# A change to a kernel

A Trainium2 kernel in raw Bass. Each change is traced through the code before it is run; then its result is given, and at the end why.

## The kernel

This version passes the check below. Parts that the changes do not touch are left out, as marked.

~~~python
from contextlib import ExitStack
import concourse.bass as bass
from concourse import mybir
ALU = mybir.AluOpType
ACT = mybir.ActivationFunctionType
F32 = mybir.dt.float32
F32R = mybir.dt.float32r
I32 = mybir.dt.int32
P = 128
T = 4
GROUP = P * T
EPS = 1e-5
NOWHERE = 1 << 28
RING = 32
LEAD = 6
PHASES = 6
BEHIND, AHEAD = 12, 5
class Counter:
    def __init__(self, sem, step=1):
        self.sem, self.step, self.base = sem, step, 0
# ... lines 21 to 24 left out
class Program:
    def __init__(self, nc, ctx, n_nodes, n_edges):
        self.nc, self.ctx, self.N, self.E = nc, ctx, n_nodes, n_edges
        self.groups = -(-n_nodes // GROUP)
        self.etiles = -(-n_edges // P)
        self.slots = self.groups * T
        self.names = {}
        self.stage = "all"
    def counter(self, name, step=1):
        if name not in self.names:
            self.names[name] = Counter(self.ctx.enter_context(self.nc.semaphore(name)), step)
        return self.names[name]
    def sb(self, ctx, name, shape, dt=F32):
        return ctx.enter_context(self.nc.sbuf_tensor(f"{name}_{self.stage}", shape, dt))
    def ps(self, ctx, name, shape=(P, 512), dt=F32):
        return ctx.enter_context(self.nc.psum_tensor(f"{name}_{self.stage}", list(shape), dt))
def constants(pr):
    nc = pr.nc
    c = pr.ctx
    pr.ident = pr.sb(c, "ident", [P, P])
    pr.ones = pr.sb(c, "ones", [1, P])
    pr.one_col = pr.sb(c, "one_col", [P, 1])
    pr.two_rows = pr.sb(c, "two_rows", [P, P], F32R)
    s_zero, s_ident, s_ones = pr.counter("ident_zeroed"), pr.counter("ident_ready"), pr.counter("ones_ready")
    with nc.Block() as block:
        @block.gpsimd
        def _(pool):
            pool.memset(pr.ident[:, :], 0.0).then_inc(s_zero.sem, 1)
            pool.memset(pr.ones[:, :], 1.0).then_inc(s_ones.sem, 1)
            pool.wait_ge(s_zero.sem, 1)
            pool.affine_select(out=pr.ident[:, :], in_=pr.ident[:, :], compare_op=ALU.not_equal, fill=1.0,
# ... lines 56 to 62 stand in the diff
    C += -C % 8
    full = E // C
    rest = E - full * C
    rows_full, rest_q = E // P, E % P
    J2 = 2 * pr.groups
    pr.t_src = pr.sb(pr.ctx, "t_src", [P, J2], I32)
    pr.t_out = pr.sb(pr.ctx, "t_out", [P, J2], I32)
    pr.t_dst = pr.sb(pr.ctx, "t_dst", [P, J2])
    pr.t_rec = pr.sb(pr.ctx, "t_rec", [P, J2])
    rec_dram = nc.dram_tensor("rec_scratch", [P * C], F32, kind="Internal").ap()
    assert 2 * pr.groups >= J + 1, "two edge tiles a group, and one to spare"
# ... lines 74 to 79 stand in the diff
        d_prev = pr.sb(c, "d_prev", [P, C], I32)
        d_next = pr.sb(c, "d_next", [P, C], I32)
        pos = pr.sb(c, "pos", [P, C])
        flag = pr.sb(c, "flag", [P, C])
        first = pr.sb(c, "first", [P, C])
        last = pr.sb(c, "last", [P, C])
        key = pr.sb(c, "key", [P, C])
        rows = pr.sb(c, "rows", [1, 4 * P])
        carry = pr.sb(c, "carry", [P, 2])
        r_src = pr.sb(c, "r_src", [P, RB, P], I32)
        r_dst = pr.sb(c, "r_dst", [P, RB, P], I32)
        r_srcf = pr.sb(c, "r_srcf", [P, RB, P])
        r_dstf = pr.sb(c, "r_dstf", [P, RB, P])
        r_rec = pr.sb(c, "r_rec", [P, RB, P])
        r_end = pr.sb(c, "r_end", [P, RB, P])
# ... lines 95 to 100 stand in the diff
        block = c.enter_context(nc.Block())
        @block.gpsimd
        def _(pool):
# ... lines 104 to 132 stand in the diff
            for b in range(RB):
                n = min(P, J - b * P)
# ... lines 135 to 140 stand in the diff
            def step(ins, k):
                ins.then_inc(s_v.sem, 1)
# ... lines 143 to 151 stand in the diff
            step(v.tensor_tensor(key[:, :], flag[:, :], pos[:, :], ALU.mult), 2)
            step(v.tensor_tensor_scan(first[:, :], key[:, :], key[:, :], 0.0, ALU.max, ALU.max), 3)
            step(v.tensor_tensor(flag[:, :], d_here[:, :], d_next[:, :], ALU.is_equal), 4)
            step(v.scalar_tensor_tensor(out=key[:, :], in0=flag[:, :], scalar=float(1 << 20),
                                        in1=pos[:, :], op0=ALU.mult, op1=ALU.add), 5)
            step(v.tensor_tensor_scan(last[:, ::-1], key[:, ::-1], key[:, ::-1], float(1 << 22),
                                      ALU.min, ALU.min), 6)
            v.wait_ge(s_pe.sem, 2)
            step(v.tensor_copy(rows[:, 0:2 * P], pc[0:1, 0:2 * P]), 7)
            step(v.tensor_tensor_scan(rows[:, 2 * P:3 * P], rows[:, 0:P], rows[:, 0:P], 0.0,
                                      ALU.max, ALU.max), 8)
            step(v.tensor_tensor_scan(rows[:, 4 * P - 1:3 * P - 1:-1], rows[:, 2 * P - 1:P - 1:-1],
# ... lines 164 to 166 left out
            step(v.tensor_scalar(rows[:, P:2 * P], rows[:, P:2 * P], float(1 << 22), None, ALU.add), 12)
            step(v.tensor_copy(rows[:, P:2 * P - 1], rows[:, 3 * P + 1:4 * P]), 13)
            v.wait_ge(s_pe.sem, 4)
            step(v.tensor_copy(carry[:, :], pc[:, 2 * P:2 * P + 2]), 14)
            step(v.tensor_scalar(first[:, :], first[:, :], carry[:, 0:1], None, ALU.max), 15)
            step(v.tensor_scalar(last[:, :], last[:, :], carry[:, 1:2], None, ALU.min), 16)
            step(v.scalar_tensor_tensor(out=flag[:, :], in0=last[:, :], scalar=1.0, in1=first[:, :],
                                        op0=ALU.add, op1=ALU.subtract), 17)
            step(v.tensor_scalar(flag[:, :], flag[:, :], 1.0, None, ALU.max), 18)
            step(v.reciprocal(key[:, :], flag[:, :]), K_REC)
            step(v.tensor_copy(r_srcf[:, :, :], r_src[:, :, :]), 20)
            step(v.tensor_copy(r_dstf[:, :, :], r_dst[:, :, :]), 21)
            step(v.memset(r_end[:, :, :], 0.0), 22)
            step(v.tensor_tensor(r_end[:, :, 0:P - 1], r_dst[:, :, 0:P - 1], r_dst[:, :, 1:P],
# ... lines 181 to 186 stand in the diff
                step(v.tensor_copy(table[:, :], pt[bank][:, 0:J2]), 25 + n)
# ... lines 188 to 193 stand in the diff
            pe.wait_ge(s_v.sem, 13)
            for n in range(2):
                pe.matmul(pc[:, 2 * P + n:2 * P + n + 1], rows[:, n * P:(n + 1) * P], pr.ones[:, 0:1],
                          start=True, stop=True).then_inc(s_pe.sem, 1)
            pe.wait_ge(s_v.sem, 24)
            pe.wait_ge(s_rec.sem, 16 * (1 + RB))
            for bank, tile in enumerate((r_srcf, r_dstf, r_rec, r_out)):
                for b in range(RB):
                    n = min(P, J2 - b * P)
                    mm = pe.transpose(pt[bank][:, b * P:b * P + n], tile[0:n, b, :], pr.ident[0:n, 0:n])
            mm.then_inc(s_pe.sem, 1)
K_REC = 19
FIRSTS, EXTRAS = T, 3
WINDOWS = FIRSTS + EXTRAS
PLACES = WINDOWS + 1
def window_tables(pr):
    nc, J, G, S = pr.nc, pr.etiles, pr.groups, pr.slots
    WB = max(n for n in range(1, P + 1) if G % n == 0)
    B = G // WB
    RB = -(-2 * G // P)
# ... lines 214 to 219 left out
    pr.t_win2 = pr.sb(c0, "t_win", [P, G * WINDOWS])
    t_win = pr.t_win2[:, :].rearrange("p (g n) -> p g n", n=WINDOWS)
    pr.t_slot = pr.sb(c0, "t_slot", [1, G * PLACES], I32)
    pr.odd = pr.sb(c0, "odd", [1, 1], I32)
    pr.iota = pr.sb(c0, "iota", [P, P])
    with ExitStack() as c:
# ... lines 226 to 237 left out
        before = pr.sb(c, "w_before", [WB, B, T + 1])
# ... lines 239 to 245 left out
        at = pr.sb(c, "w_at", [WB, B, WINDOWS], I32)
# ... lines 247 to 251 left out
        s_i, s_v, s_pe = pr.counter("win_iota"), pr.counter("win_dve"), pr.counter("win_pe")
        s_d, s_g, s_s = pr.counter("win_dram", 16), pr.counter("win_got", 16), pr.counter("win_slots", 16)
        s_m, s_x = pr.counter("win_slot_mod"), pr.counter("win_banks")
        block = c.enter_context(nc.Block())
# ... lines 256 to 259 left out
        def _(pool):
            pool.iota(pr.iota[:, :], pattern=[[1, P]], base=0, channel_multiplier=0,
                      allow_small_or_imprecise_dtypes=True)
            pool.iota(turn[:, :, :, :], pattern=[[0, B], [1, EXTRAS], [0, T]], base=0, channel_multiplier=0,
                      allow_small_or_imprecise_dtypes=True)
            pool.iota(inner[:, :, :, :], pattern=[[0, B], [0, EXTRAS], [1, T]], base=0, channel_multiplier=0,
                      allow_small_or_imprecise_dtypes=True)
            pool.iota(tile[:, :, :], pattern=[[T * WB, B], [1, T]], base=0, channel_multiplier=T,
                      allow_small_or_imprecise_dtypes=True).then_inc(s_i.sem, 1)
            pool.wait_ge(s_v.sem, LAST)
            pool.wait_ge(s_d.sem, 16)
            for n in range(NW):
                pool.indirect_dma_start(got[:, n, :], None, dst_dram,
                                        bass.IndirectOffsetOnAxis(ap=at[:, n // WINDOWS, n % WINDOWS:n % WINDOWS + 1],
                                                                  axis=0),
                                        bounds_check=RB * P - 1, oob_is_err=False).then_inc(s_g.sem, 16)
        @block.sync
        def _(sp):
            sp.dma_start(dst_dram.rearrange("(b p) q -> p b q", p=P), pr.dst_rows[:, :, :]).then_inc(s_d.sem, 16)
            sp.wait_ge(s_m.sem, 2)
            sp.dma_start(slot_dram.rearrange("(b p) s -> p b s", p=WB), slot[:, :, :]).then_inc(s_s.sem, 16)
            sp.wait_ge(s_s.sem, 16)
            sp.dma_start(pr.t_slot[:, :], slot_dram.rearrange("(a i) s -> a (i s)", a=1)).then_inc(s_s.sem, 16)
            sp.wait_ge(s_s.sem, 32)
        @block.tensor
        def _(pe):
            for b in range(RB):
                n = min(P, J2 - b * P)
                mm = pe.matmul(p_first[0:WB, b * P:b * P + n], pr.dst_rows[0:n, b, 0:1].to_broadcast([n, WB]),
                               pr.ident[0:n, 0:n], start=True, stop=True)
            mm.then_inc(s_pe.sem, 1)
            pe.wait_ge(s_v.sem, LAST)
            pe.matmul(p_bad[0:1, 0:1], bad_sum[:, :], pr.one_col[0:WB, :], start=True, stop=True).then_inc(s_pe.sem, 1)
            pe.wait_ge(s_x.sem, NW)
            for n in range(NW):
                mm = pe.transpose(p_win[n // PER][:, (n % PER) * WB:(n % PER + 1) * WB], got[:, n, :],
                                  pr.ident[0:WB, 0:WB])
            mm.then_inc(s_pe.sem, 1)
        @block.vector
        def _(v):
            steps = []
            def step(ins):
                steps.append(ins)
                ins.then_inc(s_v.sem, 1)
# ... lines 304 to 314 left out
            v.wait_ge(s_pe.sem, 1)
# ... lines 316 to 353 left out
            for n in range(EXTRAS - 1):
                step(v.scalar_tensor_tensor(out=column_of[:, :, 0], in0=column_of[:, :, n + 1], scalar=float(T ** (n + 1)),
                                            in1=column_of[:, :, 0], op0=ALU.mult, op1=ALU.add))
            v.tensor_copy(slot[:, :, WINDOWS], column_of[:, :, 0]).then_inc(s_m.sem, 1)
            v.wait_ge(s_g.sem, 16 * NW)
            for n in range(NW):
                b, w = n // WINDOWS, n % WINDOWS
                v.tensor_scalar(got[:, n, :], got[:, n, :], base[:, b, w:w + 1], None,
                                ALU.subtract).then_inc(s_x.sem, 1)
            v.wait_ge(s_pe.sem, 3)
            v.tensor_copy(pr.odd[:, :], p_bad[0:1, 0:1])
# ... lines 365 to 457 stand in the diff
    if not isinstance(k, int) or k > 0:
        eng.wait_ge(counter.sem, counter.at(k))
class At:
    def __init__(self, off, reg=None):
        self.off, self.reg = off, reg
    def n(self, more=0, times=1):
        at = (self.off + more) * times
        return at if self.reg is None else self.reg * (PHASES * times) + at
    def slot(self, depth):
        return self.off % depth
    def turn(self, depth):
        at = self.off // depth
# ... lines 470 to 474 left out
def phased(pr, eng, step):
# ... lines 476 to 478 left out
    turns = (G - LEAD - PHASES) // PHASES
# ... lines 480 to 490 left out
def narrow_pass(pr, cv):
    nc, G = pr.nc, pr.groups
    kt, fo = cv["w"], P
# ... lines 494 to 502 left out
    C = 2 if split else 1
    with ExitStack() as c:
# ... lines 505 to 516 left out
        if norm:
# ... lines 518 to 523 left out
            shift = pr.sb(c, "m_shift", [P, 2, T])
            eps = pr.sb(c, "m_eps", [P, 1])
            held_v = pr.sb(c, "m_held_v", [P, 1])
        if flat is None:
            turned = [pr.ps(c, f"m_turned{i}") for i in range(2)]
# ... lines 529 to 542 left out
        block = c.enter_context(nc.Block())
# ... lines 544 to 558 left out
        def _(sp):
# ... lines 560 to 595 left out
        def _(pool):
# ... lines 597 to 605 left out
            def mix(g):
# ... lines 607 to 609 left out
                pool.tensor_tensor(total[:, s, :, :], total[:, s, :, :], res_in[:, s, :, :],
                                   ALU.add).then_inc(s_mixed.sem, 1)
            def add_bias(g):
                s = g.slot(2)
                wait(pool, res_here[s], g.turn(2) + 1)
                pool.tensor_tensor(res_in[:, s, :, :], res_in[:, s, :, :],
                                   cv["bias"][:, :].unsqueeze(1).to_broadcast([P, T, P]),
                                   ALU.add).then_inc(s_biased.sem, 1)
# ... lines 618 to 635 left out
        def _(pe):
# ... lines 637 to 655 left out
            def places(g):
                _, at = nc.values_load_multi_w_load_instructions(
# ... lines 658 to 665 left out
            def multiply(g, at, u):
# ... lines 667 to 682 left out
                for t in range(2 * u, 2 * u + 2):
                    to = product[s][:, t * C * fo:(t * C + 1) * fo]
# ... lines 685 to 724 left out
        def _(act):
            def take_numbers(p):
                act.activation(e_idx[:, p.slot(D), :], pr.t_src[:, bass.ds(p.n(0, 2), 2)],
                               ACT.Copy).then_inc(s_index.sem, 1)
# ... lines 729 to 733 left out
            def nodes_full(g):
                s = g.slot(2)
                for k in range(kt):
# ... lines 737 to 739 left out
                    act.activation(t_full[:, s, k, :], turned[(s * kt + k) % 2][:, :], FUNC).then_inc(s_full.sem, 1)
            def to_ring(p):
                wait(act, s_eproduct, p.n(1))
                for a in range(2):
                    at = (p.n(0, 2) + a) % RING
                    ins = act.activation(ring[:, bass.ds(at * (C * fo), fo)], e_product[:, a * fo:(a + 1) * fo],
                                         ACT.Copy, scale=pr.t_rec[:, bass.ds(p.n(0, 2) + a, 1)])
                ins.then_inc(s_ringhi.sem if split else s_ring.sem, 1)
            def low_part(g):
# ... lines 749 to 751 left out
                act.activation(part[:, s, :, :], halves(s)[:, :, 1, :], ACT.Copy).then_inc(s_part.sem, 1)
            def deviation(g):
                wait(act, s_meanvar, g.n(1))
                s = g.slot(2)
                act.activation(std[:, s, :], mean_var[:, s, :, 1], ACT.Sqrt, bias=eps[:, :]).then_inc(s_std.sem, 1)
            def normalise(g):
# ... lines 758 to 760 left out
                for t in range(T - shared):
                    if shared and t == T - shared - 1:
                        wait(act, s_rest, g.n(1))
                    ins = act.activation(rows_out[:, s, t, :], total[:, s, t, :], ACT.Identity,
                                         scale=rstd[:, s, t:t + 1], bias=shift[:, s, t:t + 1])
                ins.then_inc(s_normed.sem, 1)
# ... lines 767 to 799 left out
        def _(v):
# ... lines 801 to 807 left out
            def add_up(g):
# ... lines 809 to 811 left out
                if norm:
                    wait(v, s_normed, g.n(-1))
                    if split:
                        wait(v, s_part, g.n(1))
                        v.tensor_tensor(total[:, s, :, :], high, part[:, s, :, :], ALU.add).then_inc(s_sum.sem, 1)
                    else:
# ... lines 818 to 821 left out
                        v.tensor_tensor(total[:, s, :, :], high, res_in[:, s, :, :], ALU.add).then_inc(s_sum.sem, 1)
                else:
                    wait(v, stored[s], g.turn(2))
                    if split:
                        wait(v, s_part, g.n(1))
                        v.tensor_tensor(rows_out[:, s, :, :], high, part[:, s, :, :], ALU.add).then_inc(s_sum.sem, 1)
                    else:
                        v.tensor_tensor(rows_out[:, s, :, :], high,
                                        cv["bias"][:, :].unsqueeze(1).to_broadcast([P, T, fo]),
                                        ALU.add).then_inc(s_sum.sem, 1)
            def ring_low(p):
                wait(v, s_ringhi, p.n(1))
                for a in range(2):
                    at = ((p.n(0, 2) + a) % RING) * (C * fo)
                    ins = v.scalar_tensor_tensor(out=ring[:, bass.ds(at + fo, fo)],
# ... lines 837 to 841 left out
            def moments(g):
                s = g.slot(2)
                wait(v, s_total, g.n(1))
                for t in range(T):
                    ins = v.bn_stats(stats[:, s, t, :], total[:, s, t, :])
                ins.then_inc(s_stats.sem, 1)
            def aggregate(g):
# ... lines 849 to 851 left out
                for t in range(T):
                    ins = v.bn_aggr(mean_var[:, s, t, :], stats[:, s, t, :])
# ... lines 854 to 863 left out
            def normalise_rest(g):
# ... lines 865 to 867 left out
                for t in range(T - shared, T):
                    ins = v.tensor_scalar(rows_out[:, s, t, :], total[:, s, t, :], mean_var[:, s, t, 0:1],
# ... lines 870 to 941 left out
def wide_pass(pr, cv):
    nc, G = pr.nc, pr.groups
    kt, fo = cv["w"], cv["f_out"]
# ... lines 945 to 949 left out
    with ExitStack() as c:
# ... lines 951 to 961 left out
        turned = [pr.ps(c, f"f_turned{i}") for i in range(2)]
# ... lines 963 to 972 left out
        block = c.enter_context(nc.Block())
# ... lines 974 to 988 left out
        def _(sp):
            def load_rows(g):
                wait(sp, s_turned, g.n(-1, kt))
                sp.dma_start(rows_in[:, g.slot(2), :, :], view(h, g, kt * P)).then_inc(rows_here[g.slot(2)].sem, 16)
            def store(g):
                wait(sp, s_sum, g.n(1, U))
                if is_last(g):
                    wait(sp, stored[1 - g.slot(2)], G // 2)
                sp.dma_start(view(out, g, fo), rows_out[:, g.slot(2), :, :]).then_inc(stored[g.slot(2)].sem, 16)
            def step(g, p):
                if g is None:
                    if p.off < 3:
                        load_rows(p)
                    return
                if g.reg is not None or g.off + 3 < G:
                    load_rows(g.plus(3))
                if has(g, 1):
                    store(g.plus(-1))
            phased(pr, sp, step)
            store(At(G - 1))
            for s in range(2):
                wait(sp, stored[s], G // 2)
        @block.gpsimd
        def _(pool):
            bound = pool.to_reg(pr.N - 1)
            def mark():
                return pool.tensor_tensor(held[:, :], pr.ones[:, 0:1], pr.ones[:, 0:1], ALU.mult)
            def gather(p):
                s = p.slot(D)
                for a in range(2):
                    pool.indirect_dma_start(e_rows[:, s, a, :], None, h,
                                            bass.IndirectOffsetOnAxis(ap=e_idx[:, s, a:a + 1], axis=0),
                                            bounds_check=bound, oob_is_err=False).then_inc(gathered[s].sem, 16)
            def step(g, p):
                if p is not None and (p.reg is not None or p.off + D < G):
                    wait(pool, s_index, p.n(D + 1))
                    wait(pool, s_held, p.n(1))
                    mark().then_inc(s_held.sem, 1)
                    gather(p.plus(D))
            mark().then_inc(s_held.sem, 1)
            for p in range(D):
                wait(pool, s_index, p + 1)
                gather(At(p))
            phased(pr, pool, step)
        @block.tensor
        def _(pe):
# ... lines 1035 to 1063 left out
            def multiply(g, at, u):
# ... lines 1065 to 1084 left out
                if u == 1:
                    wait(pe, s_onehot, g.n(0, 2) + 2)
                    for n in range(FIRSTS, WINDOWS):
                        to = bank[:, bass.ds(at[n + EXTRAS] * fo, fo)]
# ... lines 1089 to 1092 left out
            def project(p):
# ... lines 1094 to 1096 left out
                for a in range(2):
                    to = e_product[:, a * fo:(a + 1) * fo]
# ... lines 1099 to 1122 left out
        def _(act):
# ... lines 1124 to 1138 left out
            def ring_hi(p):
                wait(act, s_eproduct, p.n(1))
                for a in range(2):
                    ins = act.activation(ring[:, bass.ds(place(p, a), fo)], e_product[:, a * fo:(a + 1) * fo],
# ... lines 1143 to 1160 left out
        def _(v):
# ... lines 1162 to 1182 left out
            def add_up(g, u):
# ... lines 1184 to 1188 left out
                frm = product[s][:, u * per * fo:(u + 1) * per * fo].rearrange("p (t f) -> p t f", f=fo)
                v.tensor_tensor(rows_out[:, s, here, :], frm, cv["bias"][:, :].unsqueeze(1).to_broadcast([P, per, fo]),
                                ALU.add).then_inc(s_sum.sem, 1)
            def ring_lo(p):
                wait(v, s_ringhi, p.n(1))
                for a in range(2):
                    ins = v.scalar_tensor_tensor(out=ring[:, bass.ds(place(p, a) + fo, fo)],
# ... lines 1196 to 1239 left out
def dense_pass(pr, cv):
    nc, G = pr.nc, pr.groups
    kt, fo = cv["w"], cv["f_out"]
    U = fo // P
    per = T // U
    h, out, res, relu = cv["h"], cv["out"], cv.get("res"), cv["relu"]
    with ExitStack() as c:
# ... lines 1247 to 1251 left out
        turned = [pr.ps(c, f"turned{i}") for i in range(2)]
        product = [pr.ps(c, f"product{i}") for i in range(4)]
        s_in = [pr.counter(f"rows_in{i}", 16) for i in range(2)]
        s_res = [pr.counter(f"res_in{i}", 16) for i in range(2)]
        s_t, s_hi, s_lo = pr.counter("turned_ready"), pr.counter("hi_ready"), pr.counter("lo_ready")
        s_mm, s_sum, s_out = pr.counter("product_ready"), pr.counter("biased"), pr.counter("rows_ready")
        s_st = [pr.counter(f"stored{i}", 16) for i in range(2)]
        block = c.enter_context(nc.Block())
# ... lines 1260 to 1273 left out
        def _(sp):
            def load(g, s, first):
                if not first:
                    sp.wait_ge(s_t.sem, s_t.at((g - 1) * kt))
                sp.dma_start(rows_in[:, s, :, :], view(h, g, kt * P)).then_inc(s_in[s].sem, 16)
                if res is not None:
                    if not first:
                        sp.wait_ge(s_out.sem, s_out.at((g - 1) * U))
                    sp.dma_start(res_in[:, s, :, :], view(res, g, fo)).then_inc(s_res[s].sem, 16)
            def store(g, s):
                sp.wait_ge(s_out.sem, s_out.at((g + 1) * U))
# ... lines 1285 to 1303 left out
        def _(pe):
            def transposes(g, i, s):
                pe.wait_ge(s_in[s].sem, s_in[s].at(i + 1))
# ... lines 1307 to 1315 left out
            def products(g, i, s):
                pe.wait_ge(s_lo.sem, s_lo.at((g + 1) * kt))
                for u in range(U):
                    n = g * U + u
                    bank = product[(s * U + u) % 4]
                    if not (isinstance(g, int) and g * U + u < 2 * U):
                        pe.wait_ge(s_out.sem, s_out.at(n - 2 * U + 1))
                    for tt in range(per):
                        t = u * per + tt
                        to = bank[:, tt * fo:(tt + 1) * fo]
# ... lines 1326 to 1345 left out
        def _(act):
            def body(g, s, first):
                for k in range(kt):
                    n = g * kt + k
                    act.wait_ge(s_t.sem, s_t.at(n + 1))
                    if not first and k == 0:
                        act.wait_ge(s_mm.sem, s_mm.at((g - 1) * U))
                    act.activation(t_hi[:, s, k, :], turned[(s * kt + k) % 2][:, :],
                                   ACT.Relu if relu else ACT.Copy).then_inc(s_hi.sem, 1)
            each(act, body)
        @block.vector
        def _(v):
            def halves(g, s):
                for k in range(kt):
                    n = g * kt + k
                    v.wait_ge(s_hi.sem, s_hi.at(n + 1))
                    v.scalar_tensor_tensor(out=t_lo[:, s, k, :], in0=turned[(s * kt + k) % 2][:, :],
                                           scalar=0.0, in1=t_hi[:, s, k, :].bitcast(F32),
                                           op0=ALU.max if relu else ALU.add,
                                           op1=ALU.subtract).then_inc(s_lo.sem, 1)
            def sums(g, i, s, first):
                for u in range(U):
# ... lines 1368 to 1371 left out
                    to = rows_out[:, s, u * per:(u + 1) * per, :]
                    frm = product[(s * U + u) % 4][:, :].rearrange("p (t f) -> p t f", f=fo)
                    bias = cv["bias"][:, :].unsqueeze(1).to_broadcast([P, per, fo])
                    if res is None:
                        v.tensor_tensor(to, frm, bias, ALU.add).then_inc(s_out.sem, 1)
                    else:
                        v.tensor_tensor(to, frm, bias, ALU.add).then_inc(s_sum.sem, 1)
                        v.wait_ge(s_sum.sem, s_sum.at(n + 1))
                        v.wait_ge(s_res[s].sem, s_res[s].at(i + 1))
                        v.tensor_tensor(to, to, res_in[:, s, u * per:(u + 1) * per, :],
                                        ALU.add).then_inc(s_out.sem, 1)
# ... lines 1383 to 1404 left out
def edge_pass(pr, cv):
    nc, J = pr.nc, pr.etiles
    kt, fo = cv["w"], cv["f_out"]
    h, out, relu = cv["h"], cv["out"], cv["relu"]
    with ExitStack() as c:
# ... lines 1410 to 1423 left out
        s_v, s_pe, s_held = pr.counter("e_dve"), pr.counter("e_pe"), pr.counter("e_held")
        block = c.enter_context(nc.Block())
        @block.gpsimd
        def _(pool):
            def carrier(n):
                pool.wait_ge(s_held.sem, s_held.at(n))
                pool.tensor_tensor(held[:, :], pr.ones[:, 0:1], pr.ones[:, 0:1], ALU.mult).then_inc(s_held.sem, 1)
            bound = pool.to_reg(pr.N - 1)
            pool.tensor_tensor(held[:, :], pr.ones[:, 0:1], pr.ones[:, 0:1], ALU.mult).then_inc(s_held.sem, 1)
# ... lines 1433 to 1435 left out
            def add():
                pool.indirect_dma_start(out, bass.IndirectOffsetOnAxis(ap=i_out[:, :], axis=0), proj[:, :], None,
                                        bounds_check=bound, oob_is_err=False,
                                        compute_op=ALU.add).then_inc(s_add.sem, 16)
# ... lines 1440 to 1453 left out
        def _(v):
            def tile(j, first):
# ... lines 1456 to 1466 left out
                v.wait_ge(s_pe.sem, s_pe.at(3 * j + 1))
                v.tensor_scalar(same[:, :], p_dst[:, 0:P], dcol[:, :], None, ALU.is_equal).then_inc(s_v.sem, 1)
                v.wait_ge(s_pe.sem, s_pe.at(3 * j + 2))
                v.tensor_copy(sums[:, :, :].rearrange("p k n -> p (k n)"), p_sum[:, 0:kt * P]).then_inc(s_v.sem, 1)
                v.wait_ge(s_pe.sem, s_pe.at(3 * j + 3))
# ... lines 1472 to 1476 left out
        def _(pe):
            with pe.Fori(0, J) as j:
                pe.wait_ge(s_idx.sem, s_idx.at(j + 1))
                pe.matmul(p_dst[:, 0:P], dcol[:, :].to_broadcast([P, P]), pr.ident[:, :], start=True,
                          stop=True).then_inc(s_pe.sem, 1)
                pe.wait_ge(s_v.sem, s_v.at(4 * j + 2))
                for k in range(kt):
                    mm = pe.matmul(p_sum[:, k * P:(k + 1) * P], scaled[:, k * P:(k + 1) * P], same[:, :],
                                   start=True, stop=True)
                mm.then_inc(s_pe.sem, 1)
                pe.wait_ge(s_v.sem, s_v.at(4 * j + 3))
                for k in range(kt):
                    mm = pe.matmul(p_out[:, 0:fo], sums[:, k, :], cv["l32"][:, k, :], start=(k == 0),
                                   stop=(k == kt - 1))
                mm.then_inc(s_pe.sem, 1)
# ... lines 1492 to 1497 left out
def norm_pass(pr, frm, to):
    nc, G = pr.nc, pr.groups
    with ExitStack() as c:
        rows = pr.sb(c, "n_rows", [P, 2, T, P])
        done = pr.sb(c, "n_done", [P, 2, T, P])
# ... lines 1503 to 1507 left out
        s_in = [pr.counter(f"n_in{i}", 16) for i in range(2)]
        s_st = [pr.counter(f"n_st{i}", 16) for i in range(2)]
        s_eps, s_bn, s_mv, s_sd, s_rs, s_y = [pr.counter(x) for x in ("n_eps", "n_bn", "n_mv", "n_sd", "n_rs", "n_y")]
        block = c.enter_context(nc.Block())
# ... lines 1512 to 1522 left out
        def _(sp):
            def load(g, i, s):
                if not (isinstance(i, int) and i == 0):
                    sp.wait_ge(s_y.sem, s_y.at(g - 1))
                sp.dma_start(rows[:, s, :, :], view(frm, g)).then_inc(s_in[s].sem, 16)
            each(sp, load)
        @block.scalar
        def _(act):
            act.wait_ge(s_eps.sem, s_eps.at(1))
            def body(g, i, s):
                act.wait_ge(s_mv.sem, s_mv.at(g + 1))
                act.activation(std[:, s, :, 0], mv[:, s, :, 1], ACT.Sqrt, bias=eps[:, :]).then_inc(s_sd.sem, 1)
                act.wait_ge(s_y.sem, s_y.at(g + 1))
                if isinstance(g, int) and g == G - 1:
                    act.wait_ge(s_st[1 - s].sem, s_st[1 - s].at(G // 2))
                act.dma_start(view(to, g), done[:, s, :, :]).then_inc(s_st[s].sem, 16)
            each(act, body)
            for s in range(2):
                act.wait_ge(s_st[s].sem, s_st[s].at(G // 2))
        @block.vector
        def _(v):
            v.memset(eps[:, :], EPS).then_inc(s_eps.sem, 1)
            def body(g, i, s):
                v.wait_ge(s_in[s].sem, s_in[s].at(i + 1))
                for t in range(T):
                    ins = v.bn_stats(stats[:, s, t, :], rows[:, s, t, :])
                ins.then_inc(s_bn.sem, 1)
                v.wait_ge(s_bn.sem, s_bn.at(g + 1))
                v.memset(rstd[:, s, :, 0], 0.0)
                for t in range(T):
                    ins = v.bn_aggr(mv[:, s, t, :], stats[:, s, t, :])
                ins.then_inc(s_mv.sem, 1)
                v.wait_ge(s_sd.sem, s_sd.at(g + 1))
                v.reciprocal(rstd[:, s, :, 0], std[:, s, :, 0]).then_inc(s_rs.sem, 1)
                v.wait_ge(s_rs.sem, s_rs.at(g + 1))
                if not (isinstance(i, int) and i == 0):
                    v.wait_ge(s_st[s].sem, s_st[s].at(i))
                for t in range(T):
                    ins = v.tensor_scalar(done[:, s, t, :], rows[:, s, t, :], mv[:, s, t, 0:1], rstd[:, s, t, :],
                                          ALU.subtract, ALU.mult)
                ins.then_inc(s_y.sem, 1)
            each(v, body)
# ... lines 1565 to 1570 left out
def build(nc, x, src, dst, a_wl1, a_b1, a_wr1, a_wl2, a_b2, a_wr2, b_wl1, b_b1, b_wr1, b_wl2, b_b2, b_wr2,
          b_wl3, b_b3, b_wr3, out, x_flat):
    N = x.shape[0]
    def scratch(name, width):
        return nc.dram_tensor(name, [N, width], F32, kind="Internal").ap()
    h1, o1, x1 = scratch("h1", 128), scratch("o1", 128), scratch("x1", 128)
    g1, g2, o2 = scratch("g1", 256), scratch("g2", 256), scratch("o2", 128)
    with ExitStack() as ctx:
        pr = Program(nc, ctx, N, src.shape[0])
        convs = [
            dict(name="a1", h=x, out=h1, relu=False, w=1, f_out=128, turned=True, flat=x_flat, split=True, Wl=a_wl1, Wr=a_wr1, b=a_b1),
            dict(name="a2", h=h1, out=o1, relu=True, w=1, f_out=128, turned=True, Wl=a_wl2, Wr=a_wr2, b=a_b2,
                 res=x),
            dict(name="b1", h=x1, out=g1, relu=False, w=1, f_out=256, turned=False, Wl=b_wl1, Wr=b_wr1, b=b_b1),
            dict(name="b2", h=g1, out=g2, relu=True, w=2, f_out=256, turned=False, Wl=b_wl2, Wr=b_wr2, b=b_b2),
            dict(name="b3", h=g2, out=o2, relu=True, w=2, f_out=128, turned=False, biased=True, Wl=b_wl3, Wr=b_wr3, b=b_b3,
# ... lines 1587 to 1595 stand in the diff
            for cv in convs:
                pr.stage = cv["name"]
                one_pass = narrow_pass if cv["f_out"] == P else wide_pass
                one_pass(pr, dict(cv, out={"a2": x1, "b3": out}.get(cv["name"], cv["out"])))
        with nc.Else():
            for cv in convs:
                pr.stage = "general_" + cv["name"]
                dense_pass(pr, cv)
                edge_pass(pr, cv)
                if cv["name"] == "a2":
                    norm_pass(pr, o1, x1)
                if cv["name"] == "b3":
# ... lines 1608 to 1611 left out
def kernel(**inputs):
# ... lines 1613 to 1618 left out
    for name in _INS:
        a = _np.ascontiguousarray(inputs[name])
        arrays[f"in_{name}_dram"] = a
        args.append(nc.dram_tensor(f"in_{name}_dram", a.shape, _mybir.dt.from_np(a.dtype), kind="ExternalInput").ap())
    shape = inputs["x"].shape
    args.append(nc.dram_tensor("out_0_dram", shape, F32, kind="ExternalOutput").ap())
    arrays["in_x_flat_dram"] = _np.ascontiguousarray(_np.asarray(inputs["x"]).T)
    args.append(nc.dram_tensor("in_x_flat_dram", shape[::-1], F32, kind="ExternalInput").ap())
# ... lines 1627 to 1629 left out
~~~

## The check

Each version is built for the chip and then run in the instruction-level simulator with its race detector on. The run must end, and the outputs must be finite and agree with the reference within bounds. A version can fail by a data race, a semaphore race, a deadlock, NaN or inf, wrong values, a read of memory that it has not written, or a refusal by the build. The simulator fills memory that was never written with NaN and refuses most reads of bytes that still belong to an earlier tile.

## Change 1, to the kernel above

~~~diff
--- before.py
+++ after.py
@@ -56,7 +56,109 @@
                                base=0, pattern=[[-1, P]], channel_multiplier=1).then_inc(s_ident.sem, 1)
             pool.wait_ge(s_ident.sem, 1)
             pool.wait_ge(s_ones.sem, 1)
-def edge_tables(pr, src, dst):
+class Weights:
+    def __init__(self, pr, convs):
+        self.pr, self.convs = pr, convs
+        for cv in convs:
+            n = cv["name"]
+            kt, fo = cv["w"], cv["f_out"]
+            cv["l32"] = pr.sb(pr.ctx, f"{n}_l32", [P, kt, fo])
+            cv["r2"] = pr.sb(pr.ctx, f"{n}_r2", [P, kt, 2, fo], F32R)
+            cv["r_hi"], cv["r_lo"] = cv["r2"][:, :, 0, :], cv["r2"][:, :, 1, :]
+            cv["bias"] = pr.sb(pr.ctx, f"{n}_bias", [P, fo])
+            cv["r32"] = pr.sb(pr.ctx, f"{n}_r32", [P, kt, fo])
+            if fo > P:
+                cv["l2"] = pr.sb(pr.ctx, f"{n}_l2", [P, kt, 2, fo], F32R)
+            else:
+                cv["bias_row"] = pr.sb(pr.ctx, f"{n}_bias_row", [P, T, P], F32R)
+    def scratch(self, c):
+        pr, convs = self.pr, self.convs
+        self.raws = pr.sb(c, "w_raw", [P, len(convs), 2, 512])
+        self.brows = pr.sb(c, "b_row", [2, len(convs), 256])
+        self.b_hi = pr.sb(c, "b_hi", [2, P], F32R)
+        self.b_lo = pr.sb(c, "b_lo", [2, P])
+        self.zero = pr.sb(c, "b_zero", [P, T, P])
+        self.some = pr.sb(c, "b_some", [2, P])
+        self.turned = pr.ps(c, "w_turned")
+        self.spread = [pr.ps(c, f"w_spread{i}") for i in range(2)]
+        self.s_in = [pr.counter(f"w_loaded{i}", 16) for i in range(len(convs))]
+        self.s_pe, self.s_out, self.s_mid = pr.counter("w_turned"), pr.counter("w_done"), pr.counter("w_mid")
+        self.s_zero = pr.counter("w_zero")
+    def sides(self, i):
+        cv = self.convs[i]
+        n = cv["w"] * cv["f_out"]
+        if not cv["turned"]:
+            return self.raws[:, i, 0, 0:n], self.raws[:, i, 1, 0:n]
+        return self.turned[:, 2 * i * P:(2 * i + 1) * P], self.turned[:, (2 * i + 1) * P:(2 * i + 2) * P]
+    def spread_bias(self, i):
+        fo = self.convs[i]["f_out"]
+        at = sum(cv["f_out"] for cv in self.convs[0:i])
+        return self.spread[at // 512][:, at % 512:at % 512 + fo]
+    def loads(self, sp):
+        for i, cv in enumerate(self.convs):
+            kt, fo = cv["w"], cv["f_out"]
+            raw, brow = self.raws[:, i, :, :], self.brows[:, i, :]
+            for m, key in enumerate(("Wl", "Wr")):
+                if cv["turned"]:
+                    sp.dma_start(raw[:, m, 0:P], cv[key]).then_inc(self.s_in[i].sem, 16)
+                else:
+                    sp.dma_start(raw[:, m, 0:kt * fo].rearrange("p (k n) -> p k n", k=kt),
+                                 cv[key].rearrange("(k p) n -> p k n", p=P)).then_inc(self.s_in[i].sem, 16)
+            for n in range(2):
+                sp.dma_start(brow[n:n + 1, 0:fo], cv["b"].rearrange("(a n) -> a n", a=1)).then_inc(self.s_in[i].sem, 16)
+    def turns(self, pe):
+        for i, cv in enumerate(self.convs):
+            pe.wait_ge(self.s_in[i].sem, 64)
+            if cv["turned"]:
+                for m in range(2):
+                    pe.transpose(self.sides(i)[m], self.raws[:, i, m, 0:P], self.pr.ident[:, :])
+            pe.matmul(self.spread_bias(i), self.pr.ones[:, :], self.brows[0:1, i, 0:cv["f_out"]], start=True,
+                      stop=True).then_inc(self.s_pe.sem, 1)
+    def copies(self, act):
+        act.wait_ge(self.s_zero.sem, 1)
+        act.wait_ge(self.s_pe.sem, len(self.convs))
+        for i, cv in enumerate(self.convs):
+            act.wait_ge(self.s_in[i].sem, 64)
+            left, right = [t.rearrange("p (k n) -> p k n", k=cv["w"]) for t in self.sides(i)]
+            act.activation(cv["l32"][:, :, :], left, ACT.Copy)
+            act.activation(cv["r32"][:, :, :], right, ACT.Copy)
+            act.activation(cv["bias"][:, :], self.spread_bias(i), ACT.Copy)
+            if "l2" in cv:
+                act.activation(cv["l2"][:, :, 0, :], left, ACT.Copy)
+            else:
+                act.activation(cv["bias_row"][:, :, :], self.zero[:, :, :], ACT.Copy)
+            act.activation(cv["r2"][:, :, 0, :], right, ACT.Copy).then_inc(self.s_out.sem, 1)
+    def clears(self, v):
+        v.memset(self.some[:, :], 1.0)
+        v.memset(self.zero[:, :, :], 0.0).then_inc(self.s_zero.sem, 1)
+        v.wait_ge(self.s_zero.sem, 1)
+        v.tensor_copy(self.pr.two_rows[:, :], self.zero[:, 0, :]).then_inc(self.s_zero.sem, 1)
+        v.wait_ge(self.s_zero.sem, 2)
+        v.tensor_copy(self.pr.two_rows[0:2, :], self.some[:, :])
+    def low_parts(self, v):
+        done = 0
+        for i, cv in enumerate(self.convs):
+            v.wait_ge(self.s_out.sem, i + 1)
+            v.tensor_tensor(cv["r2"][:, :, 1, :], cv["r32"][:, :, :], cv["r2"][:, :, 0, :].bitcast(F32), ALU.subtract)
+            if "l2" in cv:
+                v.tensor_tensor(cv["l2"][:, :, 1, :], cv["l32"][:, :, :], cv["l2"][:, :, 0, :].bitcast(F32), ALU.subtract)
+                continue
+            brow = self.brows[:, i, 0:P]
+            v.tensor_copy(self.b_hi[:, :], brow).then_inc(self.s_mid.sem, 1)
+            v.wait_ge(self.s_mid.sem, done + 1)
+            v.tensor_tensor(self.b_lo[:, :], brow, self.b_hi[:, :].bitcast(F32), ALU.subtract).then_inc(self.s_mid.sem, 1)
+            v.wait_ge(self.s_mid.sem, done + 2)
+            v.tensor_scalar(self.b_lo[:, :], self.b_lo[:, :], self.pr.ident[0:2, 1:2], None,
+                            ALU.mult).then_inc(self.s_mid.sem, 1)
+            v.wait_ge(self.s_mid.sem, done + 3)
+            for n in range(T):
+                ins = v.scalar_tensor_tensor(out=cv["bias_row"][0:2, n, :], in0=self.b_hi[:, :].bitcast(F32),
+                                             scalar=self.pr.ident[0:2, 0:1], in1=self.b_lo[:, :],
+                                             op0=ALU.mult, op1=ALU.add)
+            ins.then_inc(self.s_mid.sem, 1)
+            v.wait_ge(self.s_mid.sem, done + 4)
+            done += 4
+def edge_tables(pr, src, dst, convs):
     nc, E = pr.nc, pr.E
     J = pr.etiles
     C = -(-E // P)
@@ -74,6 +176,7 @@
     src1, dst1 = src, dst
     RB = -(-2 * pr.groups // P)
     rec_view = rec_dram
+    weights = Weights(pr, convs)
     pr.dst_rows = pr.sb(pr.ctx, "dst_rows", [P, RB, P])
     with ExitStack() as c:
         d_here = pr.sb(c, "d_here", [P, C], I32)
@@ -95,6 +198,7 @@
         r_out = pr.sb(c, "r_out", [P, RB, P])
         pt = [pr.ps(c, f"pt{i}") for i in range(4)]
         pc = pr.ps(c, "pc")
+        weights.scratch(c)
         s_fill, s_load, s_pos = pr.counter("tab_filled"), pr.counter("tab_loaded", 16), pr.counter("tab_pos")
         s_rows = pr.counter("dst_rows_kept")
         s_v, s_pe, s_rec = pr.counter("tab_dve"), pr.counter("tab_pe"), pr.counter("tab_rec", 16)
@@ -104,29 +208,24 @@
             pool.iota(pos[:, :], pattern=[[1, C]], base=0, channel_multiplier=C,
                       allow_small_or_imprecise_dtypes=True).then_inc(s_pos.sem, 1)
         n_loads = []
+        def load(eng, to, frm):
+            eng.dma_start(to, frm).then_inc(s_load.sem, 16)
+            n_loads.append(1)
         @block.sync
         def _(sp):
-            sp.wait_ge(s_fill.sem, 5)
-            def load(to, frm):
-                sp.dma_start(to, frm).then_inc(s_load.sem, 16)
-                n_loads.append(1)
+            sp.wait_ge(s_fill.sem, 3)
             def scan_layout(tile, shift):
                 lo = 1 if shift < 0 else 0
                 if shift < 0:
-                    load(tile[0:1, 1:C], dst1[0:C - 1].rearrange("(a n) -> a n", a=1))
+                    load(sp, tile[0:1, 1:C], dst1[0:C - 1].rearrange("(a n) -> a n", a=1))
                 a, b = lo, full
-                load(tile[a:b, :], dst1[a * C + shift:b * C + shift].rearrange("(p n) -> p n", n=C))
+                load(sp, tile[a:b, :], dst1[a * C + shift:b * C + shift].rearrange("(p n) -> p n", n=C))
                 left = rest - max(shift, 0)
-                load(tile[full:full + 1, 0:left],
+                load(sp, tile[full:full + 1, 0:left],
                      dst1[full * C + shift:full * C + shift + left].rearrange("(a n) -> a n", a=1))
             for tile, shift in ((d_here, 0), (d_prev, -1), (d_next, 1)):
                 scan_layout(tile, shift)
-            for tile, arr in ((r_src, src1), (r_dst, dst1)):
-                for b in range(RB):
-                    n = min(P, rows_full - b * P)
-                    load(tile[0:n, b, :], arr[b * P * P:(b * P + n) * P].rearrange("(p n) -> p n", n=P))
-                b, p = rows_full // P, rows_full % P
-                load(tile[p:p + 1, b, 0:rest_q], arr[rows_full * P:E].rearrange("(a n) -> a n", a=1))
+            weights.loads(sp)
             sp.wait_ge(s_v.sem, K_REC)
             sp.dma_start(rec_view.rearrange("(p n) -> p n", n=C), key[:, :]).then_inc(s_rec.sem, 16)
             sp.wait_ge(s_rec.sem, 16)
@@ -135,6 +234,16 @@
                 sp.dma_start(r_rec[0:n, b, :],
                              rec_view[b * P * P:(b * P + n) * P].rearrange("(p n) -> p n", n=P)
                              ).then_inc(s_rec.sem, 16)
+        @block.scalar
+        def _(act):
+            act.wait_ge(s_fill.sem, 5)
+            for tile, arr in ((r_src, src1), (r_dst, dst1)):
+                for b in range(RB):
+                    n = min(P, rows_full - b * P)
+                    load(act, tile[0:n, b, :], arr[b * P * P:(b * P + n) * P].rearrange("(p n) -> p n", n=P))
+                b, p = rows_full // P, rows_full % P
+                load(act, tile[p:p + 1, b, 0:rest_q], arr[rows_full * P:E].rearrange("(a n) -> a n", a=1))
+            weights.copies(act)
         N_LOADS = len(n_loads)
         @block.vector
         def _(v):
@@ -143,9 +252,10 @@
                 v.wait_ge(s_v.sem, k)
             for tile in (d_here, d_prev, d_next):
                 v.memset(tile[:, :], -1).then_inc(s_fill.sem, 1)
-            v.memset(r_rec[:, :, :], 0.0)
             v.memset(r_src[:, :, :], 0).then_inc(s_fill.sem, 1)
             v.memset(r_dst[:, :, :], NOWHERE).then_inc(s_fill.sem, 1)
+            v.memset(r_rec[:, :, :], 0.0)
+            weights.clears(v)
             v.wait_ge(s_load.sem, 16 * N_LOADS)
             v.wait_ge(s_pos.sem, 1)
             step(v.tensor_tensor(flag[:, :], d_here[:, :], d_prev[:, :], ALU.not_equal), 1)
@@ -181,6 +291,7 @@
                                  ALU.is_equal), 23)
             step(v.scalar_tensor_tensor(out=r_out[:, :, :], in0=r_end[:, :, :], scalar=float(NOWHERE),
                                         in1=r_dstf[:, :, :], op0=ALU.mult, op1=ALU.add), 24)
+            weights.low_parts(v)
             v.wait_ge(s_rec.sem, 16 * (1 + RB))
             v.wait_ge(s_pe.sem, 5)
             for n, (table, bank) in enumerate(((pr.t_src, 0), (pr.t_dst, 1), (pr.t_rec, 2), (pr.t_out, 3))):
@@ -188,6 +299,7 @@
             v.tensor_copy(pr.dst_rows[:, :, :], r_dstf[:, :, :]).then_inc(s_rows.sem, 1)
         @block.tensor
         def _(pe):
+            weights.turns(pe)
             pe.wait_ge(s_v.sem, 6)
             pe.matmul(pc[0:1, 0:P], first[:, C - 1:C], pr.ident[:, :], start=True, stop=True).then_inc(s_pe.sem, 1)
             pe.matmul(pc[0:1, P:2 * P], last[:, 0:1], pr.ident[:, :], start=True, stop=True).then_inc(s_pe.sem, 1)
@@ -365,93 +477,6 @@
             for n in range(NW):
                 v.tensor_copy(t_win[:, (n // WINDOWS) * WB:(n // WINDOWS + 1) * WB, n % WINDOWS],
                               p_win[n // PER][:, (n % PER) * WB:(n % PER + 1) * WB])
-def weights(pr, convs):
-    nc = pr.nc
-    for cv in convs:
-        n = cv["name"]
-        kt, fo = cv["w"], cv["f_out"]
-        cv["l32"] = pr.sb(pr.ctx, f"{n}_l32", [P, kt, fo])
-        cv["l2"] = pr.sb(pr.ctx, f"{n}_l2", [P, kt, 2, fo], F32R)
-        cv["r2"] = pr.sb(pr.ctx, f"{n}_r2", [P, kt, 2, fo], F32R)
-        cv["r_hi"], cv["r_lo"] = cv["r2"][:, :, 0, :], cv["r2"][:, :, 1, :]
-        cv["bias"] = pr.sb(pr.ctx, f"{n}_bias", [P, fo])
-        cv["r32"] = pr.sb(pr.ctx, f"{n}_r32", [P, kt, fo])
-        cv["bias_row"] = pr.sb(pr.ctx, f"{n}_bias_row", [P, T, P], F32R)
-    with ExitStack() as c:
-        raws = pr.sb(c, "w_raw", [P, len(convs), 2, 512])
-        brows = pr.sb(c, "b_row", [2, len(convs), 256])
-        b_hi = pr.sb(c, "b_hi", [2, P], F32R)
-        b_lo = pr.sb(c, "b_lo", [2, P])
-        zero = pr.sb(c, "b_zero", [P, T, P])
-        r32 = pr.sb(c, "w_r32", [P, 2, 512])
-        pw = [pr.ps(c, f"pw{i}") for i in range(2)]
-        pbias = pr.ps(c, "pbias")
-        s_in = [pr.counter(f"w_loaded{i}", 16) for i in range(len(convs))]
-        s_pe, s_out, s_mid = pr.counter("w_turned"), pr.counter("w_done"), pr.counter("w_mid")
-        block = c.enter_context(nc.Block())
-        @block.sync
-        def _(sp):
-            for i, cv in enumerate(convs):
-                kt, fo = cv["w"], cv["f_out"]
-                raw, brow = raws[:, i, :, :], brows[:, i, :]
-                for m, key in enumerate(("Wl", "Wr")):
-                    to = raw[:, m, 0:kt * fo].rearrange("p (k n) -> p k n", k=kt)
-                    if cv["turned"]:
-                        sp.dma_start(raw[:, m, 0:P], cv[key]).then_inc(s_in[i].sem, 16)
-                    else:
-                        sp.dma_start(to, cv[key].rearrange("(k p) n -> p k n", p=P)).then_inc(s_in[i].sem, 16)
-                for n in range(2):
-                    sp.dma_start(brow[n:n + 1, 0:fo], cv["b"].rearrange("(a n) -> a n", a=1)).then_inc(s_in[i].sem, 16)
-        @block.tensor
-        def _(pe):
-            for i, cv in enumerate(convs):
-                pe.wait_ge(s_in[i].sem, 64)
-                raw, brow = raws[:, i, :, :], brows[:, i, :]
-                if i:
-                    pe.wait_ge(s_out.sem, 2 * i)
-                if cv["turned"]:
-                    for m in range(2):
-                        pe.transpose(pw[m][:, 0:P], raw[:, m, 0:P], pr.ident[:, :])
-                pe.matmul(pbias[:, 0:cv["f_out"]], pr.ones[:, :], brow[0:1, 0:cv["f_out"]], start=True,
-                          stop=True).then_inc(s_pe.sem, 1)
-        @block.vector
-        def _(v):
-            v.memset(zero[:, :, :], 0.0)
-            v.memset(r32[:, :, :], 1.0).then_inc(s_mid.sem, 1)
-            v.wait_ge(s_mid.sem, 1)
-            v.tensor_copy(pr.two_rows[:, :], zero[:, 0, :]).then_inc(s_mid.sem, 1)
-            v.wait_ge(s_mid.sem, 2)
-            v.tensor_copy(pr.two_rows[0:2, :], r32[0:2, 0, 0:P]).then_inc(s_mid.sem, 1)
-            v.wait_ge(s_mid.sem, 3)
-            for i, cv in enumerate(convs):
-                n = cv["w"] * cv["f_out"]
-                v.wait_ge(s_pe.sem, i + 1)
-                v.wait_ge(s_in[i].sem, 64)
-                raw, brow = raws[:, i, :, :], brows[:, i, :]
-                left, right = (pw[0][:, 0:n], pw[1][:, 0:n]) if cv["turned"] else (raw[:, 0, 0:n], raw[:, 1, 0:n])
-                kt, fo = cv["w"], cv["f_out"]
-                cut = lambda t: t.rearrange("p (k n) -> p k n", k=kt)
-                v.tensor_copy(cv["l32"][:, :, :], cut(left))
-                v.tensor_copy(cv["bias"][:, :], pbias[:, 0:fo])
-                v.tensor_copy(r32[:, 0, 0:n], left)
-                v.tensor_copy(r32[:, 1, 0:n], right)
-                v.tensor_copy(cv["l2"][:, :, 0, :], cut(left))
-                v.tensor_copy(cv["r2"][:, :, 0, :], cut(right))
-                v.tensor_copy(b_hi[:, :], brow[:, 0:P])
-                v.tensor_copy(cv["r32"][:, :, :], cut(right))
-                v.tensor_copy(cv["bias_row"][:, :, :], zero[:, :, :]).then_inc(s_mid.sem, 1)
-                v.wait_ge(s_mid.sem, 2 * i + 4)
-                for m, w2 in enumerate((cv["l2"], cv["r2"])):
-                    v.tensor_tensor(w2[:, :, 1, :], cut(r32[:, m, 0:n]), w2[:, :, 0, :].bitcast(F32), ALU.subtract)
-                v.tensor_tensor(b_lo[:, :], brow[:, 0:P], b_hi[:, :].bitcast(F32), ALU.subtract).then_inc(s_mid.sem, 1)
-                v.wait_ge(s_mid.sem, 2 * i + 5)
-                v.tensor_scalar(b_lo[:, :], b_lo[:, :], pr.ident[0:2, 1:2], None, ALU.mult).then_inc(s_out.sem, 1)
-                v.wait_ge(s_out.sem, 2 * i + 1)
-                for n in range(T):
-                    ins = v.scalar_tensor_tensor(out=cv["bias_row"][0:2, n, :], in0=b_hi[:, :].bitcast(F32),
-                                                 scalar=pr.ident[0:2, 0:1], in1=b_lo[:, :],
-                                                 op0=ALU.mult, op1=ALU.add)
-                ins.then_inc(s_out.sem, 1)
 def node_base(pr, g):
     return pr.N - GROUP if isinstance(g, int) and g == pr.groups - 1 else g * GROUP
 def wait(eng, counter, k):
@@ -1587,9 +1612,8 @@
                  res=x1),
         ]
         constants(pr)
-        edge_tables(pr, src, dst)
+        edge_tables(pr, src, dst, convs)
         window_tables(pr)
-        weights(pr, convs)
         odd = nc.values_load(pr.odd[0:1, 0:1], min_val=0, max_val=1 << 20,
                              skip_runtime_bounds_check_because="a count of node tiles")
         with nc.If(odd == 0):
~~~

### Trace

1. The diff, hunk by hunk.
 - H1 adds class `Weights`. It holds persistent `l32`, `r2`, `bias` and `r32`, with `l2` only for `fo > P` and `bias_row` only for `fo == P`. Its scratch is `w_raw`, `b_row`, `b_hi`, `b_lo`, `b_zero`, `b_some` and three PSUM tensors. Its counters are `w_loaded{i}`, `w_turned`, `w_done`, `w_mid` and a new `w_zero`.
 - H2 and H3 construct it and call `scratch(c)` inside `edge_tables`.
 - H4 lowers SP's wait on `s_fill` from 5 to 3, and SP then issues the weight loads.
 - H5 adds an ACT block that loads `r_src`/`r_dst` and runs `copies`.
 - H6 moves the `r_rec` memset and adds `clears`.
 - H7 adds `low_parts` after step 24. H8 puts `turns` first on PE.
 - H9 removes the old weights block. H10 changes the calls.

2. PSUM space. `pt` takes four banks, `pc` one, `w_turned` one and `w_spread` two, eight in all. The Trainium skill's PSUM page gives 8 banks per partition, so it fits exactly. Turned convs are i=0,1 (a1, a2), with columns 0:128, 128:256, 256:384 and 384:512. Bias offsets for widths 128,128,256,256,128 are 0, 128 and 256 in bank 0, then 512 and 768, which become 0:256 and 256:384 in bank 1. No slice crosses a bank.

3. SBUF growth. Scratch per partition is 20480 (`w_raw`) + 5120 + 512 + 512 + 2048 + 512 = 29184 bytes. The persistent set is `l32` 5120, `r2` 10240, `r32` 5120, `bias` 3584, `l2` 6144 and `bias_row` 6144, or 36352. It existed before, but now overlaps the table scratch. N and E are not printed, so no total can be formed. The edge scratch has rows of `C`, about E/128, and of `RB*P`; nothing shows it near the limit.

4. Fills against loads. Vector increments `s_fill` on `d_here`, `d_prev`, `d_next` (1, 2, 3), then `r_src` (4) and `r_dst` (5). SP waits 3 and writes only the `d_*` tiles. ACT runs `act.wait_ge(s_fill.sem, 5)` and writes only `r_src`/`r_dst`. Could SP still touch an `r_*` tile early? It writes `r_rec` only after `sp.wait_ge(s_v.sem, K_REC)`, and the moved `r_rec` memset precedes every `step` on the in-order Vector queue. That closes.

5. `s_load` now gets increments from two queues. Can Vector pass with one load outstanding? Its only wait is `16 * N_LOADS`, the sum of all loads on both queues, so it needs every increment. `N_LOADS = len(n_loads)` follows both the SP and ACT blocks, and `load` is defined ahead of both. Weight loads use `s_in[i]`, not `s_load`, so they do not inflate the count.

6. Weight loads. Each conv gets two matrix DMAs and two bias-row DMAs, 4 x 16 = 64. PE and ACT each wait for 64, the full total, which meets the DMA page's rule that only the full count means all data landed. For b2, n = 2*256 = 512 fills the raw side; b1 and b3 use 256; the turned ones use 128. Every column read is loaded. `brows` has both rows 0 and 1 loaded over 0:fo.

7. PE `turns`. For a1 two transposes go to `w_turned`, then a matmul into `spread` increments `s_pe` to 1; this continues to 5 at b3. Several `start=True` writes share a bank: does one erase an earlier result? The PSUM page says `first_mm` clears the bits over the bank and not the data, and nothing here accumulates. `ones` and `ident` come from the earlier `constants` block.

8. ACT `copies`. The waits ahead of the loop are `s_zero >= 1` and `s_pe >= 5`. After 5, PE never writes `w_turned` or `w_spread` again; its later work is in `pc` and `pt`, so PE and ACT no longer share a bank. The increment of 5 rides on the last matmul and PE completes matmuls in order, so the earlier transposes are done. Operands: ACT reads SBUF raws or PSUM as `[P,kt,fo]`, and its writes go to SBUF tensors, F32R included, as `t_hi` in `dense_pass` also shows. No ACT instruction reads or overwrites what another in this list wrote, or overwrites what another reads, so no same-engine wait is needed.

9. Vector `clears`. `some` is set to 1, then `zero` to 0 with `s_zero`=1; a wait; `two_rows` cleared with `s_zero`=2; a wait; then rows 0:2 copied from `some`. Is `some` complete at its read? It precedes `zero` on Vector and the wait for 1 is on that later memset; the queue is FIFO. The final `two_rows` copy has no increment; its readers are in passes after this block exits. ACT's read of `zero` overlaps only Vector's read of it, as nobody rewrites `zero`.

10. Vector `low_parts`. It waits `s_out >= i+1`; ACT increments on conv i's last activation, after `l32`, `r32`, `bias`, `l2` or `bias_row`, and `r2` high. For a1, done=0: `b_hi` gives mid 1, the subtraction 2, the scaling 3, the last of four `bias_row` writes 4, each waited. a2 runs 5 to 8. b1 and b2 `continue` after their low halves. b3 runs 9 to 12. The final wait of each protects `b_hi` and `b_lo` from reuse. Is `brow` ordered without a direct wait on `s_in`? ACT's increment follows its own `act.wait_ge(self.s_in[i].sem, 64)`, so the chain DMA, ACT, Vector holds. `bias_row[0:2]` overwrites ACT's zeros after the same wait.

11. Values. The high half is the F32R rounding of the source, and the low half is `r32` minus it. `r32` is an fp32 copy of the same source, as the removed temporary was. The bias arithmetic with `ident[0:2,0:1]` and `ident[0:2,1:2]` is unchanged. All two-input operands start at partition 0, so no quadrant mismatch arises.

12. Deadlock. SP issues weight loads before waiting `s_v` 19. PE waits for those loads, then for `s_v` 6. Vector's steps to 6 need fills, loads and `s_pos`; step 7 needs `tab_pe` 2, which PE reaches after `turns`. ACT needs `s_fill` 5, `s_zero` 1 and the five `w_turned`. `low_parts` needs ACT, while PE's last transposes need only `s_v` 24 and `s_rec`, both met without `low_parts`. No cycle.

13. Names. `l2` is missing for a1, a2 and b3, and `bias_row` for b1 and b2. Printed readers are `edge_pass` with `l32`, and `dense_pass`, `wide_pass` and `narrow_pass` with `bias`. The `project` operands in the narrow and wide passes are left out, so this cannot be closed there. Old `pw`, `pbias` and `w_r32` have no printed reader left. The removed block's waits all served its own accesses, and `window_tables` reads none of its results.

14. Weighing. No ordering, count or bank fault was found. The riskiest new access is Vector's read of ACT-written `r2`/`r32` and DMA-written `brows`, closed by `v.wait_ge(self.s_out.sem, i + 1)` behind ACT's waits for 5 and 64. What remains is an unseen reader of the dropped `l2` or `bias_row`, and the unformed SBUF total. The forecast is a pass.

Verdict before the run: it passes the check (chance of passing: 84 in 100).

### Result

The version passed the check. It also gave the right result on a Trainium2 chip.

## Why change 1 passed

A near version failed with a data race:

~~~text
PsumBankConflict: PSUM bank conflict (core 0): PE WRITE(w_turned_all) and the earlier Activation READ(w_turned_all) both use PSUM bank 5, partitions 0-31, and nothing orders them: the earlier instruction is Activation instruction #15 and engine PE is only synchronized with Activation instructions through #0.
Prior Instruction I-133 : ACT Activation out=[dt.float32r@a1_r2_all_set:[[256, 128], [1, 128]]] in=[dt.float32@w_turned_all_set+128:[[512, 128], [1, 128]], 0, 1, 0] func=ActivationFunctionType.Copy  update:S[w_done]++1
[cut]
~~~

From that version to this one:

~~~diff
--- before.py
+++ after.py
@@ -117,6 +117,6 @@
     def copies(self, act):
         act.wait_ge(self.s_zero.sem, 1)
+        act.wait_ge(self.s_pe.sem, len(self.convs))
         for i, cv in enumerate(self.convs):
-            act.wait_ge(self.s_pe.sem, i + 1)
             act.wait_ge(self.s_in[i].sem, 64)
             left, right = [t.rearrange("p (k n) -> p k n", k=cv["w"]) for t in self.sides(i)]
~~~

The tightest point is the shared PSUM bank `w_turned`. PE transposes a1 into columns 0:256 and a2 into columns 256:512 of it, and ACT reads all four slices. The columns are disjoint, but the PSUM page says a TensorE write and a ScalarE access in one bank and quadrant at the same time collide whatever the addresses. The message applies the same bank-level rule.

The line that keeps it right is `act.wait_ge(self.s_pe.sem, len(self.convs))`. ACT starts its PSUM reads only after the fifth `w_turned` increment. That increment sits on the last bias matmul, and PE completes matmuls in order. PE's later writes go to `pc` and `pt`.

The near version waited `i + 1` inside the loop. With `s_pe` at 1, ACT could read a1's slices while PE, which waits only on `s_in`, transposed a2 into the same bank. The message names this: I-133 writes `a1_r2_all_set` from `w_turned_all_set+128` on bank 5, with PE synchronized with ACT only through #0. The two `w_spread` banks, each shared by several convs' biases, are closed by the same line; no message names them.

The trace in hindsight. The forecast was right. Step 8 decided it: it reads the wait as `s_pe >= 5` and finds that PE leaves `w_turned` and `w_spread` alone afterwards. Step 14 ranks Vector's read of `r2`/`r32` and `brows` as riskiest, while the near version broke at the PE and ACT sharing that step 8 had closed. The byte sums 29184 and 36352 and the `w_mid` count up to 12 recount correctly. Step 13 rested on left-out lines for readers of the dropped `l2` and `bias_row`, and step 3 could not form the SBUF total. The pass settles that this build fits and that the exercised path lacks neither name.

To carry over. When per-item work on PE is packed into one shared PSUM bank and another engine evacuates it, check that the first read waits for the last PE write to that bank, not just for the item being read, or that PE's later writes to that bank wait for the reads before them, even where the columns are disjoint.
